# A change to a kernel

A Trainium2 kernel in raw Bass. Each change is traced through the code before it is run; then its result is given, and at the end why.

## The inputs

From the reference program:

~~~python
kernel_name = 'mk_xattn_seq_d4_seqx_r4_45b73f'
~~~

The reference program's inputs, by name, type and shape:

~~~text
x: float32 [8, 512, 256]
ctx_1024: float32 [8, 512, 256]
mask_BxSxS2_bk0: bool [8, 512, 512]
mask_SxS_bk1: bool [512, 512]
L0_xattn_qn_w: float32 [256]
L0_xattn_qn_b: float32 [256]
L0_xattn_cn_w: float32 [256]
L0_xattn_cn_b: float32 [256]
L0_xattn_n2_w: float32 [256]
L0_xattn_n2_b: float32 [256]
L0_xattn_q_w: float32 [256, 256]
L0_xattn_kv_w: float32 [256, 512]
L0_xattn_proj_w: float32 [256, 256]
L0_xattn_proj_b: float32 [256]
L0_xattn_fc1_w: float32 [256, 1024]
L0_xattn_fc1_b: float32 [1024]
L0_xattn_fc2_w: float32 [1024, 256]
L0_xattn_fc2_b: float32 [256]
L1_xattn_ca_qw: float32 [256, 256]
L1_xattn_ca_qb: float32 [256]
L1_xattn_ca_kw: float32 [256, 256]
L1_xattn_ca_kb: float32 [256]
L1_xattn_ca_vw: float32 [256, 256]
L1_xattn_ca_vb: float32 [256]
L1_xattn_ca_ow: float32 [256, 256]
L1_xattn_ca_ob: float32 [256]
L1_xattn_sa_qw: float32 [256, 256]
L1_xattn_sa_qb: float32 [256]
L1_xattn_sa_kw: float32 [256, 256]
L1_xattn_sa_kb: float32 [256]
L1_xattn_sa_vw: float32 [256, 256]
L1_xattn_sa_vb: float32 [256]
L1_xattn_sa_ow: float32 [256, 256]
L1_xattn_sa_ob: float32 [256]
L1_xattn_w1: float32 [256, 1024]
L1_xattn_b1: float32 [1024]
L1_xattn_w2: float32 [1024, 256]
L1_xattn_b2: float32 [256]
L1_xattn_ln1_g: float32 [256]
L1_xattn_ln1_b: float32 [256]
L1_xattn_ln2_g: float32 [256]
L1_xattn_ln2_b: float32 [256]
L1_xattn_ln3_g: float32 [256]
L1_xattn_ln3_b: float32 [256]
L2_xattn_ln1_g: float32 [256]
L2_xattn_ln1_b: float32 [256]
L2_xattn_w_qkv: float32 [768, 256]
L2_xattn_w_prj1: float32 [256, 256]
L2_xattn_b_prj1: float32 [256]
L2_xattn_ln2_g: float32 [256]
L2_xattn_ln2_b: float32 [256]
L2_xattn_w_q: float32 [256, 256]
L2_xattn_w_kv: float32 [512, 256]
L2_xattn_w_prj2: float32 [256, 256]
L2_xattn_b_prj2: float32 [256]
L2_xattn_ln3_g: float32 [256]
L2_xattn_ln3_b: float32 [256]
L2_xattn_w_fc1: float32 [1024, 256]
L2_xattn_b_fc1: float32 [1024]
L2_xattn_w_fc2: float32 [256, 1024]
L2_xattn_b_fc2: float32 [256]
L3_xattn_wq: float32 [256, 1024]
L3_xattn_wk: float32 [256, 1024]
L3_xattn_wv: float32 [256, 1024]
L3_xattn_wo: float32 [1024, 256]
L3_xattn_norm_w: float32 [256]
~~~

## The kernel

This version passes the check below. Parts that the changes do not touch are left out, as marked.

~~~python
from contextlib import ExitStack
import numpy as np
import concourse.bass as bass
from concourse import mybir
P = 128
B = 8
S = 512
D = 256
C = D // P
T = S // P
H = 16
DH = D // H
DL = 64
HL = H * DL
# ... lines 15 to 19 left out
NP = H // 2
PAIRS = B * NP
QC = S // DL
# ... lines 23 to 34 left out
CAUSAL = 3
# ... lines 36 to 42 left out
def uses_at(text):
    return [(int(names[0]), use) for names in (part.split() for part in text.split(",")) for use in names[1:]]
def columns_of(use):
    return slice(HALF * int(use[2]), HALF * (int(use[2]) + 1)) if use[2:] else slice(0, S)
# ... lines 47 to 52 left out
NXT_USES = {True: uses_at("6 x0, 7 x1, 9 q0, 16 k0, 21 q1, 23 k1, 24 m0, 27 v0, 29 v1"),
            False: uses_at("6 x0, 7 x1, 9 q00, 10 q01, 11 k00, 13 k01, 21 q10, 23 q11, 25 k10, 26 m0, 27 k11, 29 v0, 31 v1")}
# ... lines 55 to 60 left out
        last = [(0, 1, 1)] + 3 * [(1, 1, 0)] if out > IN_BLOCK else 4 * [(0, 0, 0)]
# ... lines 62 to 72 left out
class Body:
    def __init__(self, prev, cur, nxt, count_masks=False):
# ... lines 75 to 91 left out
        self.order = {(who, u): i for i, (_, who, u) in enumerate(self.uses)}
    def maxima(self):
        n, steps = LEADS[self.mlp] if self.cur is not None else 2 * STEPS, []
        for i, counts in enumerate(maxima_plan(self.mlp, self.out)):
            if self.cur is None and i < STEPS // 2:
                steps.append(([], [], []))
                continue
            step = []
            for k in counts:
                pairs = range(n, n + k)
                n += k
                step.append([divmod(at, 2 * STEPS) for at in pairs if at < 2 * STEPS or self.nxt is not None])
            steps.append(tuple(step))
# ... lines 105 to 109 left out
def tail_extras(n, kt):
    b, m = divmod(n, NP)
    names = []
    if kt == 0 and n + 2 < PAIRS:
# ... lines 114 to 132 stand in the diff
class Place:
    def __init__(self, body, before, step=0, i=0):
        self.body, self.before, self.step, self.i = body, before, step, i
    def fills(self, who, use):
        return self.i * self.step + (self.before + self.body.order[who, use])
    def start(self):
        return self.i * self.step + self.before
    def named(self, who, begins):
        return [use for _, owner, use in self.body.uses if owner == who and use.startswith(begins)]
# ... lines 142 to 145 left out
def schedule():
    out = [(0, [(Body(None, None, 0), None, None, 0)])]
    for s in range(5):
        out.append((0, [(Body(s - 1 if s else None, s, s), B - 1, 0, 1)]))
        out.append((B // 2 - 1, [(Body(s, s, s), o - 1, o, o + 1) for o in (1, 2)]))
        out.append((0, [(Body(s, s, s + 1 if s < 4 else None, count_masks=s == 1), B - 2, B - 1, 0)]))
    out.append((0, [(Body(4, None, None), B - 1, None, None)]))
    return out
def with_leads(parts):
    bodies = [body for _, part in parts for body, *_ in part]
    for body, after in zip(bodies, bodies[1:]):
        body.out = LEADS[after.mlp]
    return parts
SCHEDULE = with_leads(schedule())
FILLS = sum(len(body.uses) * max(turns, 1) for turns, bodies in SCHEDULE for body, *_ in bodies)
# ... lines 161 to 165 left out
for _s in BIASED:
    VECS[f"kb{_s}"] = C
    for _n in ("q", "k"):
        VECS[f"{_n}0_{_s}"] = VECS[f"{_n}1_{_s}"] = C
VECS["k0"] = VECS["k1"] = VECS["mine0"] = VECS["mine1"] = 1
# ... lines 171 to 201 left out
def build(nc, x, ctx, ctxT, maskB, maskBT, maskS, maskST, vecs, wa, wm1, wm2, w5, eye, tri, triT, out):
    with ExitStack() as stack:
        def sb(name, shape, dt=F32):
            return stack.enter_context(nc.sbuf_tensor(name, shape, dt))
        def ps(name, shape):
            return stack.enter_context(nc.psum_tensor(name, shape, F32))
        def semaphore(name):
            return stack.enter_context(nc.semaphore(name))
        sem = {n: semaphore(n) for n in PER[0]}
        small_full = semaphore("small_full")
        small_read = semaphore("small_read")
        tail_small_full = [semaphore(f"tail_small_full{i}") for i in range(2)]
        tail_small_read = [semaphore(f"tail_small_read{i}") for i in range(2)]
        consts_in = semaphore("consts_in")
        consts_set = semaphore("consts_set")
        qkv_in = semaphore("qkv_in")
        wo_in = semaphore("wo_in")
        wm_in = semaphore("wm_in")
        w5_in = semaphore("w5_in")
        maskS_in = semaphore("maskS_in")
        pensS = semaphore("pensS")
        valid_set = semaphore("valid_set")
        valid_out = semaphore("valid_out")
        valid_in = semaphore("valid_in")
        tail_set = semaphore("tail_set")
        tail_x_in = [semaphore(f"tail_x_in{i}") for i in range(2)]
        tail_c_in = [semaphore(f"tail_c_in{i}") for i in range(2)]
        tail_stats = semaphore("tail_stats")
        tail_moments = semaphore("tail_moments")
        tail_variance = semaphore("tail_variance")
        tail_rstd = semaphore("tail_rstd")
        tail_normed = semaphore("tail_normed")
        tail_s_full = semaphore("tail_s_full")
        tail_s_read = semaphore("tail_s_read")
# ... lines 236 to 242 stand in the diff
            return u.b * PER[u.s][name] + (AHEAD.get(name, 0) + B * sum(PER[i][name] for i in range(u.s)) + k)
        def wait_taken(eng, place, who, use):
            eng.wait_ge(small_read, place.fills(who, use) + 2)
        def walk(eng, run):
            before = 0
            for turns, bodies in SCHEDULE:
                step = sum(len(body.uses) for body, *_ in bodies)
                def one_turn(i, before):
                    for body, *bs in bodies:
                        units = [None if st is None else Unit(st, 2 * i + o if turns else o, o % 2)
                                 for st, o in zip((body.prev, body.cur, body.nxt), bs)]
                        run(Place(body, before, step if turns else 0, i), *units)
                        before += len(body.uses)
                if turns:
                    with eng.Fori(0, turns) as i:
                        one_turn(i, before)
                else:
                    one_turn(0, before)
                before += step * max(turns, 1)
                yield before
            assert before == FILLS
        def tail_bank(name):
            return TAIL_AT[name] % 2
        def tail_fills(name):
            return TAIL_AT[name] // 2
        x_mid = nc.dram_tensor("x_mid", (B, S, D), F32).ap()
        o_mid = nc.dram_tensor("o_mid", (2, G, P, S), F32).ap()
        r_mid = nc.dram_tensor("r_mid", (2, G, 4, S), F32).ap()
        valid_mid = nc.dram_tensor("valid_mid", (1, S), F32).ap()
        xw = sb("xw", [P, T, D])
        xe = sb("xe", [P, T, D])
        xn = sb("xn", [P, T, D])
        hT = sb("hT", [P, C, S])
        cT = sb("cT", [P, C, S])
        gel = sb("gel", [P, FC, S])
        gel_flat = gel[:].rearrange("p m n -> p (m n)")
        stats = sb("stats", [P, 2, T, 6])
        mom = sb("mom", [P, 2, T, 2])
        var = sb("var", [P, 4, T])
        rstd = sb("rstd", [P, 2, T])
# ... lines 283 to 290 stand in the diff
        oN = sb("oN", [P, 4, S])
        sums = sb("sums", [P, DL])
        rsum = sb("rsum", [P, 2, DL])
        nmb4 = sb("nmb4", [P, G, T, P], BF16)
        pens = sb("pens_sb", [P, 3, T * S], BF16)
        log_limit = sb("log_limit", [P, 1])
        valid = sb("valid", [P, S])
        valid64 = sb("valid64", [P, DL])
        vtmp = sb("vtmp", [P, S])
        Wqkv = sb("Wqkv", [P, N_QKV])
        Wo = sb("Wo", [P, N_WO])
        W1 = sb("W1", [P, C, FF])
        W2 = sb("W2", [P, FC, D])
        vec = sb("vec", [P, NVEC])
        v_row = Wqkv[:, 3 * C * D:]
        o_row, z_row = Wo[:, C * D:(C + 1) * D], Wo[:, (C + 1) * D:]
# ... lines 307 to 318 stand in the diff
        oT = out5[:, 1, 0:2 * S].rearrange("p (a n) -> p a n", a=2)
        pensM = [pens[:, 0, :], pens[:, 1, :]]
        pensE = [pens[:, 2, :], out5[:, 1, 6 * S:8 * S].bitcast(BF16)]
        lims = [parts[:, i * T * S:(i + 1) * T * S] for i in range(2)]
        masks = out5[:, 1, 2 * S:4 * S].bitcast(U8).rearrange("p (a n) -> p a n", a=2)
        cw = gel_flat[:, 0:T * D].rearrange("p (t d) -> p t d", t=T)
        cn = gel_flat[:, T * D:2 * T * D].rearrange("p (t d) -> p t d", t=T)
        hM = out5[:, 1, 4 * S:6 * S].rearrange("p (c n) -> p c n", c=C)
        oC, rB = oN[:, 0:C, :], oN[:, C:2 * C, :]
# ... lines 328 to 350 stand in the diff
            return tiles[u.parity if u.s == 0 else 0]
        def rows_of(j):
            return slice(32 * j, 32 * (j + 1))
        psS_both = ps("psS", [P, 2, S])
        psT_all = ps("psT", [P, 4, S])
        psS = [psS_both[:, i, :] for i in range(2)]
        psT = [psT_all[:, i, :] for i in range(4)]
        psO = ps("psO", [P, S])
        small = ps("small", [P, S])
        psO5 = [psO[:], psT[2]]
        tail_small = [small[:], psT[3]]
        block = stack.enter_context(nc.Block())
        @block.sync
        def _(sp):
# ... lines 365 to 372 left out
            def gather_outputs(u):
# ... lines 374 to 376 left out
                sp.dma_start(sums[:], strips[:, :, DH, :].rearrange("g j (q n) -> g j q n", n=DL)).then_inc(sem["sums_in"], 16)
                for c in range(C):
                    for a in range(2):
                        g = 2 * c + a
                        sp.dma_start(oC[DL * a:DL * (a + 1), c, :], strips[g, :, 0:DH, :]).then_inc(sem["o_in"], 16)
            def spread_recips(u):
                sp.wait_ge(sem["recip"], count("recip", u, PER[u.s]["recip"]))
                sp.dma_start(r_mid[u.parity].rearrange("g j (q n) -> (g j q) n", n=DL), rsum[:, 0, :]).then_inc(sem["recip_out"], 16)
                sp.wait_ge(sem["recip_out"], count("recip_out", u, 16))
                for c in range(C):
                    rows = r_mid[u.parity, 2 * c:2 * c + 2].rearrange("a j n -> (a j) n")
                    rows = bass.AP(tensor=rows.tensor, offset=rows.offset, ap=[list(rows.ap[0]), [0, DH], list(rows.ap[1])])
                    sp.dma_start(rB[:, c, :], rows).then_inc(sem["recip_in"], 16)
            def store(place, u):
                dst = tokens(at_row(x_mid, u))
                wait_taken(sp, place, "prev", "z" if u.s in MLP else place.last("prev", "y"))
                sp.dma_start(dst, xe[:]).then_inc(sem["x_out"], 16)
# ... lines 394 to 435 left out
            for dst, src in ((vec[:], vecs), (ident[:], eye), (trif[:, 0], tri), (trif[:, 1], triT)):
                sp.dma_start(dst, src).then_inc(consts_in, 16)
# ... lines 438 to 441 left out
            for n, _ in enumerate(walk(sp, body)):
                s, kind = divmod(n - 1, 3)
                if n >= 1 and s < 5 and kind == 0:
                    if s:
                        sp.wait_ge(sem["x_out"], AHEAD["x_out"] + 16 * B * s)
# ... lines 447 to 454 left out
                if n == 6:
# ... lines 456 to 459 left out
                    sp.dma_start(valid64[:], copies.rearrange("h (q n) -> h q n", n=DL)).then_inc(valid_in, 16)
            sp.wait_ge(sem["x_out"], AHEAD["x_out"] + 16 * B * 5)
            for b in range(B):
# ... lines 463 to 465 left out
                if b >= 2:
                    name = f"k{NP * (b - 1) - 1}"
                    sp.wait_ge(tail_small_full[tail_bank(name)], tail_fills(name) + 1)
                sp.dma_start(c5[b % 2], ctxT[b].rearrange("(c p) n -> p c n", p=P)).then_inc(tail_c_in[b % 2], 16)
                if b == 0:
                    for i, dst in enumerate((Wq5[:], Wk5, Wv5, Wo5)):
                        sp.dma_start(dst, w5[i].rearrange("p (c n) -> p c n", c=NP if i == 3 else C)).then_inc(w5_in, 16)
                if b >= 1:
                    name = f"y{b - 1}_{T - 1}"
                    sp.wait_ge(tail_small_read[tail_bank(name)], tail_fills(name) + 2)
                    sp.dma_start(tokens(out[b - 1]), x5[(b - 1) % 2][:]).then_inc(out_stored, 16)
            name = f"y{B - 1}_{T - 1}"
            sp.wait_ge(tail_small_read[tail_bank(name)], tail_fills(name) + 2)
            sp.dma_start(tokens(out[B - 1]), x5[(B - 1) % 2][:]).then_inc(out_stored, 16)
            sp.wait_ge(out_stored, 16 * B)
        @block.tensor
        def _(pe):
# ... lines 483 to 496 left out
            def max_scores(place, u, i, k, ahead):
                g, qt = divmod(i, T)
# ... lines 499 to 513 left out
            def exp_scores(place, u, i):
                g, kt = divmod(i, T)
                c, a, q = g // 2, g % 2, u.parity
                q0 = kt * P if u.s == CAUSAL else 0
# ... lines 518 to 536 left out
            def outputs(place, u, i):
                g, kt = divmod(i, T)
                q0 = kt * P if u.s == CAUSAL else 0
# ... lines 540 to 550 left out
            def fill(place, who, use, prev, cur, nxt):
                u = {"prev": prev, "cur": cur, "nxt": nxt}[who]
                dst = small
# ... lines 554 to 560 left out
                if kind == "k" and use == place.first(who, "k0") and u.s not in OWN_KEYS and u.s:
# ... lines 562 to 564 left out
                if kind == "q" and use == place.first(who, "q0"):
# ... lines 566 to 570 left out
                if kind in "xch":
                    last = transposes(dst, int(use[1]), cn if kind == "c" else xn)
                elif kind in "qkv":
                    keys = hT if u.s in OWN_KEYS else cT
                    i = int(use[1])
                    if kind == "v":
                        last = token_major(dst, tiles_of(use), keys, C, wv)
                    else:
                        last = projection(dst, wq if kind == "q" else wk, slice(i * P, (i + 1) * P), hT if kind == "q" else keys,
                                          columns_of(use))
                elif kind == "m":
                    for qt in range(T):
                        last = nc.tensor.matmul(dst[:, qt * P:(qt + 1) * P], nmb4[:, int(use[1]), qt, :], identb[:],
                                                start=True, stop=True)
                elif kind == "y":
                    last = token_major(dst, tiles_of(use), oC, C, wo)
                else:
                    for kt in range(T):
                        last = nc.tensor.matmul(dst[:], onesb[:], pensE[0][:, kt * S:(kt + 1) * S], start=kt == 0, stop=kt == T - 1)
                last.then_inc(small_full, 1)
            def hidden(place, u, m):
                if m >= 2:
                    pe.wait_ge(sem["f_read"], count("f_read", u, m - 1))
                for c in range(C):
                    if m == 0:
                        pe.wait_ge(small_read, place.fills("prev", f"h{c}") + 2)
                    last = nc.tensor.matmul(psT[m % 2], W1[:, c, m * P:(m + 1) * P], hM[:, c, :], start=c == 0, stop=c == C - 1)
                last.then_inc(sem["f_full"], 1)
            def from_hidden(place, u, t, part):
                if t == 0 and part == 0:
                    pe.wait_ge(sem["f_read"], count("f_read", u, FC))
                dst = psT[2] if t < 2 else small[:]
                for m in range(FC // 2 * part, FC // 2 * (part + 1)):
                    last = nc.tensor.matmul(dst[:, (t % 2) * D:(t % 2 + 1) * D], gel[:, m, t * P:(t + 1) * P], W2[:, m, :],
                                            start=m == 0, stop=m == FC - 1)
                if t == 1 and part:
                    last.then_inc(sem["z_full"], 1)
                if t == 3 and part:
                    last.then_inc(small_full, 1)
            def mlp(place, u, cur, nxt):
# ... lines 611 to 620 left out
                for t in range(T):
                    for part in range(2):
                        from_hidden(place, u, t, part)
                        maximum_next(FC + 2 * t + part)
            def body(place, prev, cur, nxt):
# ... lines 626 to 629 left out
                for i, (before, beside, after) in enumerate(place.body.maxima()):
                    late = place.body.at(2 * i + 1)
                    long = any(use in ("q0", "q1", "k0", "k1", "w") for _, use in late)
                    after_mlp = place.body.mlp and i == MLP_AFTER + 1
                    maxima(before)
# ... lines 635 to 658 left out
            for n, _ in enumerate(walk(pe, body)):
                s, kind = divmod(n - 1, 3)
# ... lines 661 to 664 left out
            def tail_fill(name):
                bank = tail_bank(name)
                dst = tail_small[bank]
                kind = name[0]
                i, part = (int(k) for k in (name[1:] + "_0").split("_")[:2])
                if kind == "x":
                    pe.wait_ge(tail_normed, i + 1)
                if kind == "q" and i % NP == 0:
                    for c in range(C):
                        done = f"x{i // NP}_{c}"
# ... lines 675 to 682 stand in the diff
                    pe.wait_ge(tail_o_scaled, NP * (i + 1))
                pe.wait_ge(tail_small_read[bank], tail_fills(name) + 1)
                if kind == "x":
                    last = transposes(dst, part, xn)
                elif kind in "qk":
                    b, m = divmod(i, NP)
                    last = projection(dst, Wq5 if kind == "q" else Wk5, slice(m * P, (m + 1) * P), hT if kind == "q" else c5[b % 2])
                elif kind == "v":
                    t, half = divmod(part, 2)
# ... lines 692 to 700 stand in the diff
                else:
                    last = token_major(dst, (part,), o5[i % 2], NP, Wo5)
                last.then_inc(tail_small_full[bank], 1)
            def tail_max_scores(at):
                n, qt = divmod(at, T)
                if qt == 0:
                    for name in (f"q{n}", f"k{n}"):
                        pe.wait_ge(tail_small_read[tail_bank(name)], tail_fills(name) + 2)
# ... lines 709 to 716 stand in the diff
                if kt == 0:
                    name = f"m{n}"
                    pe.wait_ge(tail_small_read[tail_bank(name)], tail_fills(name) + 2)
# ... lines 720 to 752 stand in the diff
                tail_exp_scores(at)
                if at + T + 1 < T * PAIRS:
                    tail_max_scores(at + T + 1)
# ... lines 756 to 764 stand in the diff
            for name in TAIL_END:
                tail_fill(name)
        @block.scalar
        def _(act):
            def exponentials(u, i, nth):
                pair = 1 - nth if u.s in MASKED else nth
                q0 = (i % T) * P if u.s == CAUSAL else 0
# ... lines 772 to 774 left out
                two = slice(2 * pair, 2 * pair + 2)
                nc.scalar.activation(probs[:, i % 2, two, q0:S], psT_all[:, two, q0:S], ACT.Exp, scale=float(DH) ** -0.5)\
                    .then_inc(sem["exp_done"], 1)
            def take_outputs(u, g):
# ... lines 779 to 781 left out
                nc.scalar.activation(oT[:, g % 2, :], psO[:], ACT.Copy).then_inc(sem["o_out"], 1)
            def take(place, who, use, prev, cur, nxt):
# ... lines 784 to 794 left out
                elif kind in "qk":
                    for a in range(2):
                        if u.s in BIASED:
                            bias = v_(f"{kind}{a}_{u.s}", c)
                        else:
                            bias = 0.0 if kind == "q" else v_(f"k{a}")
                        last = nc.scalar.activation((Qf if kind == "q" else Kf)[:, u.parity, a, c, tokens], src[:, tokens], ACT.Identity,
# ... lines 802 to 806 left out
            def maximum_penalties(u):
                return nc.scalar.activation(masking(pensM, u), masks[:, 0, :], ACT.Copy, scale=-BIG)
            def score_penalties(u):
                return nc.scalar.activation(masking(pensE, u), masks[:, 1, :], ACT.Copy, scale=-BIG)
            def limits(u):
                return nc.scalar.activation(masking(lims, u), masks[:, 1, :], ACT.Exp, bias=log_limit[:, 0:1], scale=-2.0 * LOG_LIMIT)
            def gelus(u):
                for m in range(FC):
                    act.wait_ge(sem["f_full"], count("f_full", u, m + 1))
                    nc.scalar.activation(gel[:, m, :], psT[m % 2], ACT.Gelu, bias=v_(f"f{u.s}", m)).then_inc(sem["f_read"], 1)
            def body(place, prev, cur, nxt):
                for slot in range(SLOTS):
                    i, half = divmod(slot, 2)
                    if half == 0 and cur is not None:
# ... lines 821 to 826 left out
                    if half == 0 and i % T == 0 and i and cur is not None:
# ... lines 828 to 838 left out
            nc.scalar.activation(identb[:], ident[:], ACT.Copy)
            nc.scalar.activation(tri_row[:, S - P:S], trif[:, 0], ACT.Copy)
            nc.scalar.activation(trib[:], trif[:], ACT.Copy).then_inc(consts_set, 1)
            for n, _ in enumerate(walk(act, body)):
                if n == 4:
                    act.wait_ge(maskS_in, 32)
                    maximum_penalties(Unit(2, 0, 0))
                    score_penalties(Unit(2, 0, 0))
                    limits(Unit(2, 0, 0)).then_inc(pensS, 1)
# ... lines 848 to 854 stand in the diff
                act.wait_ge(tail_small_full[bank], tail_fills(name) + 1)
# ... lines 856 to 884 stand in the diff
                for t in tiles:
                    last = nc.vector.bn_stats(stats[:, k, t, :], src[:, t, :])
                return last
            def aggregate(k):
# ... lines 889 to 891 left out
            def halves(part):
                return range(2 * part, 2 * part + 2)
            def before_attention(u, src, n, part):
                last = token_moments(0, src, halves(part))
                if part == 0:
# ... lines 897 to 901 left out
            def normalise(k, src, dst, tiles=range(T), centre=True):
                for t in tiles:
                    r = rstd[:, k, t:t + 1]
                    if centre:
                        last = nc.vector.tensor_scalar(dst[:, t, :], src[:, t, :], mom[:, k, t, 0:1], r, ALU.subtract, ALU.mult)
                    else:
                        last = nc.vector.tensor_scalar(dst[:, t, :], src[:, t, :], r, None, ALU.mult)
                return last
            def maximum(u, i, k):
                g, qt = divmod(i, T)
                n = (qt + 1) * P if u.s == CAUSAL else S
                row = MAX_ROW[g % 2] + DL * (1 - k)
                dve.wait_ge(sem["s_full"], count("s_full", u, 2 * i + k + 1))
                if reads(u.s) == 2:
                    penalty = tri_row[:, S - n:S] if u.s == CAUSAL else masking(pensM, u)[:, qt * S:(qt + 1) * S]
# ... lines 917 to 921 left out
                    for e in range(2):
                        at = row + 32 * e
                        nc.vector.tensor_tensor_reduce(junk[:, e, 0:n], psS[e][:, 0:n], penalty, 1.0, -3.0e38,
                                                       ALU.add, ALU.max, nmb4[:, g, qt, at:at + 1]).then_inc(sem["s_read"], 1)
                else:
                    nc.vector.tensor_reduce(nmb4[:, g, qt, row:row + 33:32], psS_both[:, :, 0:n], AX, ALU.max)\
# ... lines 928 to 935 left out
            def take(place, who, use, prev, cur, nxt):
# ... lines 937 to 942 left out
                if kind == "v":
                    for i, t in enumerate(tiles_of(use)):
                        dst = V[:, u.parity, t, :, 0:DH]
                        values = src[:, i * D:(i + 1) * D].rearrange("p (h d) -> p h d", h=H)
                        if u.s in BIASED:
                            last = nc.vector.tensor_tensor(dst, values, v_row.rearrange("p (h d) -> p h d", h=H), ALU.add)
                        else:
                            last = nc.vector.tensor_copy(dst, values)
                elif kind == "h":
                    c = int(use[1])
                    last = nc.vector.tensor_scalar(hM[:, c, :], src[:], v_(f"gm{u.s}", c), v_(f"bm{u.s}", c), ALU.mult, ALU.add)
                elif kind == "m":
                    g = int(use[1])
                    with_max = Qf[:, u.parity, g % 2, g // 2, :]
                    last = nc.vector.tensor_tensor(with_max, with_max, src[:], ALU.subtract)
                elif kind == "y":
# ... lines 959 to 963 left out
                    last = nc.vector.tensor_tensor(xs, xs, values, ALU.add)
                else:
                    last = nc.vector.tensor_scalar(valid[:], src[:], 1.0 / BIG, float(S), ALU.mult, ALU.add)
                last.then_inc(small_read, 1)
                if kind == "w":
                    dve.wait_ge(small_read, place.fills(who, use) + 2)
                    nc.vector.tensor_scalar(vtmp[:], valid[:], 1.0, None, ALU.min).then_inc(valid_set, 1)
                    dve.wait_ge(valid_set, 1)
                    nc.vector.reciprocal(valid[:], vtmp[:]).then_inc(valid_set, 1)
                    dve.wait_ge(valid_set, 2)
                    nc.vector.tensor_tensor(valid[:], valid[:], vtmp[:], ALU.mult).then_inc(valid_set, 1)
            def reciprocals(u):
                dve.wait_ge(sem["sums_in"], count("sums_in", u, 16))
                if u.s != 2:
                    nc.vector.reciprocal(rsum[:, 0, :], sums[:]).then_inc(sem["recip"], 1)
                    return
                nc.vector.reciprocal(rsum[:, 1, :], sums[:]).then_inc(sem["recip"], 1)
                dve.wait_ge(sem["recip"], count("recip", u, 1))
                nc.vector.tensor_tensor(rsum[:, 0, :], rsum[:, 1, :], valid64[:], ALU.mult).then_inc(sem["recip"], 1)
            def take_hidden(place, u, k):
                src = (psT[2], small[:])[k]
# ... lines 985 to 990 left out
                nc.vector.tensor_tensor(xs, xs, src.rearrange("p (t n) -> p t n", t=2), ALU.add)\
# ... lines 992 to 1039 left out
            def body(place, prev, cur, nxt):
# ... lines 1041 to 1044 left out
                for i, (before, beside, after) in enumerate(place.body.maxima()):
# ... lines 1046 to 1048 left out
                    maxima(before)
# ... lines 1050 to 1052 left out
                    maxima(beside)
                    between(place, 2 * i + 1, prev, nxt)
                    for who, use in place.body.at(2 * i + 1):
                        take(place, who, use, prev, cur, nxt)
                    maxima(after)
# ... lines 1058 to 1064 stand in the diff
            nc.vector.memset(nmb4[:], 0.0).then_inc(consts_set, 1)
            nc.vector.memset(scratch[:, 2:3], 0.0).then_inc(sem["x_out"], AHEAD["x_out"])
            nc.vector.memset(scratch[:, 0:1], 0.0).then_inc(small_read, 1)
            for i in range(2):
                nc.vector.memset(scratch[:, i + 4:i + 5], 0.0).then_inc(tail_small_read[i], 1)
            dve.wait_ge(consts_in, 16 * 4)
            dve.wait_ge(consts_set, 3)
            for n, _ in enumerate(walk(dve, body)):
                if n == 5:
                    dve.wait_ge(pensS, 1)
                if n == 7:
                    dve.wait_ge(valid_in, 16)
# ... lines 1077 to 1100 stand in the diff
                nc.vector.tensor_reduce(nmb[n % 2][:, qt, 0:P:DL], psS_both[:], AX, ALU.max, negate=True).then_inc(tail_s_read, 1)
            def tail_moments_of(b):
                dve.wait_ge(tail_x_in[b % 2], 16 * (b // 2 + 1))
                token_moments(0, x5[b % 2], range(T)).then_inc(tail_stats, 1)
                dve.wait_ge(tail_stats, b + 1)
                nc.vector.memset(scratch[:, 3:4], 0.0)
                aggregate(0).then_inc(tail_moments, 1)
            def tail_normalise(b):
                dve.wait_ge(tail_rstd, b + 1)
# ... lines 1110 to 1119 stand in the diff
                tail_take(name)
            for at in range(T + 1):
                tail_maximum(at)
# ... lines 1123 to 1136 stand in the diff
        def _(pool):
            def rsqrt(u, n):
                pool.wait_ge(sem["moments"], count("moments", u, n))
                nc.gpsimd.tensor_tensor(var[:, 0, :], mom[:, 0, :, 1], eps[:, 0, :], ALU.add).then_inc(sem["variance"], 1)
                pool.wait_ge(sem["variance"], count("variance", u, n))
                nc.gpsimd.tensor_tensor(rstd[:, 0, :], var[:, 0, :], mhalf[:], ALU.pow).then_inc(sem["rstd"], 1)
            def rsqrt_mlp(u):
                pool.wait_ge(sem["moments_m"], count("moments_m", u, 1))
                nc.gpsimd.tensor_tensor(var[:, 3, :], mom[:, 1, :, 1], eps[:, 0, :], ALU.add).then_inc(sem["variance_m"], 1)
                pool.wait_ge(sem["variance_m"], count("variance_m", u, 1))
                nc.gpsimd.tensor_tensor(rstd[:, 1, :], var[:, 3, :], mhalf[:], ALU.pow).then_inc(sem["rstd_m"], 1)
            def bias_x(r):
                for t in range(T):
                    last = nc.gpsimd.tensor_tensor(xe[:, t, :], xe[:, t, :], r, ALU.add)
                return last
            def q_low(place, u, c):
                wait_taken(pool, place, "nxt", place.last("nxt", f"q{c}"))
                nc.gpsimd.tensor_tensor(var[:, 1 + c, :], mhalf[:], mhalf[:], ALU.mult)
                nc.gpsimd.tensor_copy(Qb[:, u.parity, :, c, :], Qf[:, u.parity, :, c, :]).then_inc(sem["q_low"], 1)
            def scale(u):
                pool.wait_ge(sem["o_in"], count("o_in", u, 64))
                pool.wait_ge(sem["recip_in"], count("recip_in", u, 32))
                nc.gpsimd.tensor_tensor(oC, oC, rB, ALU.mult).then_inc(sem["o_scaled"], 1)
# ... lines 1160 to 1178 left out
            def tail_rsqrt(b):
                pool.wait_ge(tail_moments, b + 1)
                nc.gpsimd.tensor_tensor(var[:, 1, :], mom[:, 0, :, 0], mom[:, 0, :, 0], ALU.mult).then_inc(tail_variance, 1)
                pool.wait_ge(tail_variance, 3 * b + 1)
                nc.gpsimd.tensor_tensor(var[:, 2, :], mom[:, 0, :, 1], var[:, 1, :], ALU.add).then_inc(tail_variance, 1)
                pool.wait_ge(tail_variance, 3 * b + 2)
# ... lines 1185 to 1199 stand in the diff
            pool.wait_ge(consts_set, 3)
            pool.wait_ge(consts_in, 16 * 4)
# ... lines 1202 to 1213 stand in the diff
def columns(v):
    return v.reshape(-1, P).T
def grouped(w):
    return w.reshape(C, 4, 2, DH, -1).transpose(0, 2, 1, 3, 4).reshape(D, -1)
def one_parity(v, a, at_max):
    rows = np.zeros((D // 32, 32), v.dtype)
    rows[:, DH * a:DH * (a + 1)] = v.reshape(-1, 32)[:, DH * a:DH * (a + 1)]
    rows[:, MAX_ROW[a]] = at_max
    return rows.reshape(D)
def kernel(**inputs):
# ... lines 1224 to 1253 left out
    for e in range(2):
        for i, n in ((1, "ca"), (2, "sa")):
            vectors[f"q{e}_{i}"] = one_parity(L1[f"{n}_qb"], e, 0.0)
            vectors[f"k{e}_{i}"] = one_parity(L1[f"{n}_kb"], e, 1.0)
# ... lines 1258 to 1261 left out
    arrays = {
# ... lines 1263 to 1266 left out
        "wm1": np.stack([in_chunks(w).reshape(P, C, FF) for w, _ in mlps]),
        "wm2": np.stack([in_chunks(w).reshape(P, FC, D) for _, w in mlps]),
# ... lines 1269 to 1274 left out
    out = nc.dram_tensor("out", (B, S, D), F32, kind="ExternalOutput").ap()
# ... lines 1276 to 1278 left out
~~~

## The check

Each version is built for the chip and then run in the instruction-level simulator with its race detector on. The run must end, and the outputs must be finite and agree with the reference within bounds. A version can fail by a data race, a semaphore race, a deadlock, NaN or inf, wrong values, a read of memory that it has not written, or a refusal by the build. The simulator fills memory that was never written with NaN and refuses most reads of bytes that still belong to an earlier tile.

## Change 1, to the kernel above

~~~diff
--- before.py
+++ after.py
@@ -114,19 +114,19 @@
         names.append(f"q{n + 2}")
     if kt == 1 and n + 2 < PAIRS:
         names.append(f"k{n + 2}")
-    if kt == 1 and m == 5 and b + 1 < B:
+    if kt == 3 and m == 5 and b + 1 < B:
         names += [f"x{b + 1}_{c}" for c in range(C)]
-    if kt == 2 and n:
-        names.append(f"s{n - 1}")
     if kt == 3 and n + 1 < PAIRS:
         names.append(f"m{n + 1}")
-    if kt >= 2 and m in (1, 2) and b:
-        names.append(f"y{b - 1}_{2 * m + kt - 4}")
-    if kt >= 2 and 3 <= m < 7 and b + 1 < B:
-        names.append(f"v{b + 1}_{2 * m + kt - 8}")
+    if kt == 3 and 1 <= m < T and b:
+        names += [f"y{b - 1}_{t}" for t in ((0,), (1,), (2, 3))[m - 1]]
+    if kt == 2 and m < T:
+        names.append(f"v{b}_{2 * m + 1}")
+    if kt == 2 and m >= T and b + 1 < B:
+        names.append(f"v{b + 1}_{2 * (m - T)}")
     return names
-TAIL_FIRST = [f"x0_{c}" for c in range(C)] + ["q0", "k0", "q1", "k1"] + [f"v0_{i}" for i in range(2 * T)] + ["m0"]
-TAIL_END = [f"s{PAIRS - 1}"] + [f"y{B - 1}_{t}" for t in range(T)]
+TAIL_FIRST = [f"x0_{c}" for c in range(C)] + ["q0", "k0", "q1", "k1"] + [f"v0_{2 * t}" for t in range(T)] + ["m0"]
+TAIL_END = [f"y{B - 1}_{t}" for t in range(T)]
 TAIL = TAIL_FIRST + [name for at in range(PAIRS * T) for name in tail_extras(*divmod(at, T))] + TAIL_END
 TAIL_AT = {name: i for i, name in enumerate(TAIL)}
 assert len(TAIL_AT) == len(TAIL)
@@ -236,7 +236,9 @@
         tail_st_full = semaphore("tail_st_full")
         tail_exp_done = semaphore("tail_exp_done")
         tail_pv_done = semaphore("tail_pv_done")
-        tail_summed = semaphore("tail_summed")
+        tail_o_out = semaphore("tail_o_out")
+        tail_sums_out = semaphore("tail_sums_out")
+        tail_recip = semaphore("tail_recip")
         tail_o_scaled = semaphore("tail_o_scaled")
         out_stored = semaphore("out_stored")
         def count(name, u, k):
@@ -283,8 +285,8 @@
         eps = sb("eps", [P, 2, T])
         mhalf = sb("mhalf", [P, T])
         scratch = sb("scratch", [P, 16])
-        parts = sb("parts", [P, 8 * S + P], BF16)
-        low5 = sb("low5", [P, 2, 8 * S])
+        parts = sb("parts", [P, 8 * S], BF16)
+        low5 = sb("low5", [P, 2 * 8 * S])
         out5 = sb("out5", [P, 2, 8 * S])
         V = sb("V", [P, 2, T, H, 32])
         probs = sb("probs", [P, 2, 4, S])
@@ -307,12 +309,11 @@
         ident = sb("ident", [P, P])
         identb = sb("identb", [P, P], BF16)
         onesb = sb("onesb", [P, P], BF16)
-        onesf = sb("onesf", [P, DL])
         trib = sb("trib", [P, 2, P], BF16)
         tri_row = sb("tri_row", [P, S], BF16)
         trif = probs[:, 0, 0, 0:2 * P].rearrange("p (a n) -> p a n", a=2)
-        Qf = low5[:, 0].rearrange("p (u a c n) -> p u a c n", u=2, a=2, c=C)
-        Kf = low5[:, 1].rearrange("p (u a c n) -> p u a c n", u=2, a=2, c=C)
+        Qf = low5[:, 0:8 * S].rearrange("p (u a c n) -> p u a c n", u=2, a=2, c=C)
+        Kf = low5[:, 8 * S:16 * S].rearrange("p (u a c n) -> p u a c n", u=2, a=2, c=C)
         Qb = out5[:, 0, 0:4 * S].bitcast(BF16).rearrange("p (u a c n) -> p u a c n", u=2, a=2, c=C)
         Kb = out5[:, 0, 4 * S:6 * S].bitcast(BF16).rearrange("p (u c n) -> p u c n", u=2, c=C)
         junk = out5[:, 0, 6 * S:8 * S].rearrange("p (a n) -> p a n", a=2)
@@ -328,23 +329,29 @@
         Wq5, Wk5 = W1, W2[:].rearrange("p a b -> p (a b)").rearrange("p (c n) -> p c n", c=C)
         Wv5 = pens[:, 0:2].rearrange("p a b -> p (a b)").bitcast(F32).rearrange("p (c n) -> p c n", c=C)
         Wo5 = gel_flat[:, 0:NP * D].rearrange("p (m n) -> p m n", m=NP)
-        V5 = [low5[:, i].rearrange("p (t n) -> p t n", t=T) for i in range(2)]
+        V5 = low5[:, 0:T * NP * 3 * DL].rearrange("p (t m n) -> p t m n", t=T, m=NP)
         o5 = [out5[:, i].rearrange("p (m n) -> p m n", m=NP) for i in range(2)]
         P5 = [probs[:].rearrange("p a j n -> p (a j) n")[:, 2 * i:2 * i + 2, :] for i in range(T)]
-        pacc = [oN[:, 2 * i:2 * i + 2, :] for i in range(2)]
+        o_raw, o_sum = ([oN[:, 2 * k + i, :] for i in range(2)] for k in range(2))
         V_flat = V[:].rearrange("p a t h d -> p (a t h d)")
-        Q5 = [V_flat[:, i * S:(i + 1) * S] for i in range(3)]
-        K5 = [V_flat[:, i * S:(i + 1) * S] for i in range(3, 6)]
+        of_heads = [V_flat[:, i * S:(i + 1) * S] for i in range(8)] + [gel_flat[:, i * S:(i + 1) * S] for i in range(4, 8)]
+        K5 = [of_heads[2 * i:2 * i + 2] for i in range(3)]
+        Q5 = [of_heads[2 * i + 6:2 * i + 8] for i in range(3)]
         qb5 = [parts[:, i * S:(i + 1) * S] for i in range(2)]
         kb5 = [parts[:, i * S:(i + 1) * S] for i in range(2, 4)]
-        mrows = [parts[:, i * S:(i + 1) * S] for i in range(4, 6)]
         nmb_flat = parts[:, 6 * S:8 * S]
         nmb = [nmb_flat[:, i * S:(i + 1) * S].rearrange("p (t n) -> p t n", t=T) for i in range(2)]
-        pick_max = parts[:, 8 * S:8 * S + P]
         x5 = [xw, xe]
         c5 = [cT[:], Wqkv[:, 0:C * S].rearrange("p (c n) -> p c n", c=C)]
         wq, wk, wv = (Wqkv[:, i * C * D:(i + 1) * C * D].rearrange("p (c n) -> p c n", c=C) for i in range(3))
         wo = Wo[:, 0:C * D].rearrange("p (c n) -> p c n", c=C)
+        def rows5(j):
+            return slice(DL * j, DL * (j + 1))
+        def with_ones(kt, h):
+            return V5[:, kt, h // 2, DL * (h % 2):DL * (h % 2 + 2)]
+        def pairs5(kt, half):
+            at = V5[:, kt, 4 * half:4 * half + 4, :].rearrange("p m (a n) -> p m a n", a=3)
+            return at[:, :, 0:3:2, :]
         def v_(name, i=0):
             return vec[:, VCOL[name] + i:VCOL[name] + i + 1]
         def masking(tiles, u):
@@ -675,8 +682,6 @@
                         pe.wait_ge(tail_small_read[tail_bank(done)], tail_fills(done) + 2)
                 if kind in "kv":
                     pe.wait_ge(tail_c_in[(i // NP if kind == "k" else i) % 2], 16 * ((i // NP if kind == "k" else i) // 2 + 1))
-                if kind == "s":
-                    pe.wait_ge(tail_summed, 3 * i + 3)
                 if kind == "m":
                     pe.wait_ge(tail_s_read, T * (i + 1))
                 if kind == "y":
@@ -692,9 +697,6 @@
                     for c in range(C):
                         last = nc.tensor.matmul(dst, c5[i % 2][:, c, t * P:(t + 1) * P], Wv5[:, c, half * S:(half + 1) * S],
                                                 start=c == 0, stop=c == C - 1)
-                elif kind == "s":
-                    for j in range(2):
-                        last = nc.tensor.matmul(dst[DL * j:DL * (j + 1), :], onesf[:], pacc[i % 2][:, j, :], start=True, stop=True)
                 elif kind == "m":
                     for qt in range(T):
                         last = nc.tensor.matmul(dst[:, qt * P:(qt + 1) * P], nmb[i % 2][:, qt, :], identb[:], start=True, stop=True)
@@ -709,8 +711,8 @@
                 if at:
                     pe.wait_ge(tail_s_read, at)
                 for j in range(2):
-                    rows = slice(DL * j, DL * (j + 1))
-                    last = nc.tensor.matmul(psS[j], qb5[n % 2][rows, qt * P:(qt + 1) * P], kb5[n % 2][rows, :], start=True, stop=True)
+                    rows = rows5(j)
+                    last = nc.tensor.matmul(psS[1 - j], qb5[n % 2][rows, qt * P:(qt + 1) * P], kb5[n % 2][rows, :], start=True, stop=True)
                 last.then_inc(tail_s_full, 1)
             def tail_exp_scores(at):
                 n, kt = divmod(at, T)
@@ -720,33 +722,28 @@
                 if at:
                     pe.wait_ge(tail_exp_done, at)
                 for j in range(2):
-                    rows = slice(DL * j, DL * (j + 1))
-                    nc.tensor.matmul(psT[j], K5[n % 3][rows, kt * P:(kt + 1) * P], Q5[n % 3][rows, :], start=True, stop=False)
-                for j in range(2):
-                    rows = slice(DL * j, DL * (j + 1))
-                    last = nc.tensor.matmul(psT[j], pick_max[rows, :], mrows[n % 2][rows, :], start=False, stop=True)
+                    last = nc.tensor.matmul(psT[j], K5[n % 3][j][:, kt * P:(kt + 1) * P], Q5[n % 3][j], start=True, stop=True)
                 last.then_inc(tail_st_full, 1)
             def tail_outputs(at):
                 n, kt = divmod(at, T)
                 b, m = divmod(n, NP)
                 pe.wait_ge(tail_exp_done, at + 1)
-                if kt == 0 and n >= 2:
-                    pe.wait_ge(tail_o_scaled, n - 1)
+                if kt == 0 and n:
+                    pe.wait_ge(tail_o_out, n)
+                    pe.wait_ge(tail_sums_out, n)
                 for j in range(2):
-                    h = 2 * m + j
-                    last = nc.tensor.matmul(psO5[n % 2][DL * j:DL * (j + 1), :], V5[b % 2][:, kt, h * DL:(h + 1) * DL],
-                                            P5[kt][:, j, :], start=kt == 0, stop=kt == T - 1)
+                    last = nc.tensor.matmul(psO5[j], with_ones(kt, 2 * m + j), P5[kt][:, j, :], start=kt == 0, stop=kt == T - 1)
                 last.then_inc(tail_pv_done, 1)
             pe.wait_ge(w5_in, 16 * 4)
             pe.wait_ge(small_read, FILLS + 1)
-            pe.wait_ge(tail_set, 2)
+            pe.wait_ge(tail_set, 3)
             for name in TAIL_FIRST[:-1]:
                 tail_fill(name)
             for at in range(T + 1):
                 tail_max_scores(at)
             tail_fill(TAIL_FIRST[-1])
-            for i in range(2 * T):
-                name = f"v0_{i}"
+            for t in range(T):
+                name = f"v0_{2 * t}"
                 pe.wait_ge(tail_small_read[tail_bank(name)], tail_fills(name) + 2)
             for at in range(T * PAIRS):
                 n, kt = divmod(at, T)
@@ -756,9 +753,10 @@
                 for name in tail_extras(n, kt):
                     tail_fill(name)
                 if at:
-                    if at % (T * NP) == 1:
-                        for i in range(2 * T):
-                            name = f"v{n // NP}_{i}"
+                    if at > 1 and at % (T * T) == 1:
+                        half = at // (T * T) % 2
+                        for t in range(T):
+                            name = f"v{n // NP}_{2 * t + half}"
                             pe.wait_ge(tail_small_read[tail_bank(name)], tail_fills(name) + 2)
                     tail_outputs(at - 1)
             tail_outputs(T * PAIRS - 1)
@@ -848,7 +846,7 @@
             def tail_take(name):
                 kind = name[0]
                 i, part = (int(k) for k in (name[1:] + "_0").split("_")[:2])
-                if kind in "sy" or (kind == "v" and part % 2):
+                if kind == "y" or (kind == "v" and part % 2):
                     return
                 bank = tail_bank(name)
                 src = tail_small[bank]
@@ -856,29 +854,45 @@
                 if kind == "x":
                     last = nc.scalar.activation(hT[:, part, :], src[:], ACT.Copy, scale=v_("g5", part))
                 elif kind == "q":
-                    nc.scalar.activation(Q5[i % 3], src[:], ACT.Copy)
+                    for j in range(2):
+                        nc.scalar.activation(Q5[i % 3][j][rows5(j)], src[rows5(j)], ACT.Copy)
                     last = nc.scalar.activation(qb5[i % 2], src[:], ACT.Copy)
                 elif kind == "k":
-                    nc.scalar.activation(K5[i % 3], src[:], ACT.Copy)
+                    for j in range(2):
+                        nc.scalar.activation(K5[i % 3][j][rows5(j)], src[rows5(j)], ACT.Copy)
                     last = nc.scalar.activation(kb5[i % 2], src[:], ACT.Copy)
                 elif kind == "v":
-                    last = nc.scalar.activation(V5[i % 2][:, part // 2, 0:S], src[:], ACT.Copy)
+                    if i:
+                        act.wait_ge(tail_pv_done, T * (NP * i - T))
+                    last = nc.scalar.activation(pairs5(part // 2, 0), src[:].rearrange("p (m a n) -> p m a n", m=4, a=2), ACT.Copy)
                 else:
-                    last = nc.scalar.activation(mrows[i % 2], src[:], ACT.Copy)
+                    for j in range(2):
+                        last = nc.scalar.activation(Q5[i % 3][j][rows5(1 - j)], src[rows5(1 - j)], ACT.Copy)
                 last.then_inc(tail_small_read[bank], 1)
             def tail_exponentials(at):
                 n, kt = divmod(at, T)
                 act.wait_ge(tail_st_full, at + 1)
                 if n:
                     act.wait_ge(tail_pv_done, at - T + 1)
-                    act.wait_ge(tail_summed, 3 * (n - 1) + max(kt, 1))
                 nc.scalar.activation(P5[kt], psT_all[:, 0:2, :], ACT.Exp).then_inc(tail_exp_done, 1)
+            def tail_sums(n):
+                act.wait_ge(tail_pv_done, T * (n + 1))
+                if n >= 2:
+                    act.wait_ge(tail_recip, n - 1)
+                for j in range(2):
+                    last = nc.scalar.activation(o_sum[n % 2][rows5(j)], psO5[j][rows5(1 - j)], ACT.Copy)
+                last.then_inc(tail_sums_out, 1)
+            act.wait_ge(tail_set, 3)
             for name in TAIL_FIRST:
                 tail_take(name)
             for at in range(T * PAIRS):
+                n, kt = divmod(at, T)
                 tail_exponentials(at)
-                for name in tail_extras(*divmod(at, T)):
+                for name in tail_extras(n, kt):
                     tail_take(name)
+                if kt == 0 and n:
+                    tail_sums(n - 1)
+            tail_sums(PAIRS - 1)
         @block.vector
         def _(dve):
             def token_moments(k, src, tiles):
@@ -1058,7 +1072,6 @@
                     if place.body.mlp and i == MLP_AFTER:
                         mlp(place, prev, cur, nxt)
             nc.vector.memset(V[:], 1.0)
-            nc.vector.memset(onesf[:], 1.0)
             nc.vector.memset(onesb[:], 1.0)
             nc.vector.memset(tri_row[:, 0:S - P], 0.0)
             nc.vector.memset(log_limit[:], LOG_LIMIT)
@@ -1077,24 +1090,34 @@
             def tail_take(name):
                 kind = name[0]
                 i, part = (int(k) for k in (name[1:] + "_0").split("_")[:2])
-                if kind not in "svy" or (kind == "v" and part % 2 == 0):
+                if kind not in "vy" or (kind == "v" and part % 2 == 0):
                     return
                 bank = tail_bank(name)
                 src = tail_small[bank]
                 dve.wait_ge(tail_small_full[bank], tail_fills(name) + 1)
                 if kind == "v":
-                    nc.vector.tensor_copy(V5[i % 2][:, part // 2, S:2 * S], src[:]).then_inc(tail_small_read[bank], 1)
-                elif kind == "y":
+                    if i:
+                        dve.wait_ge(tail_pv_done, T * NP * i)
+                    nc.vector.tensor_copy(pairs5(part // 2, 1), src[:].rearrange("p (m a n) -> p m a n", m=4, a=2)).then_inc(tail_small_read[bank], 1)
+                else:
                     xs = x5[i % 2][:, part, :]
                     nc.vector.tensor_tensor(xs, xs, src[:, 0:D], ALU.add).then_inc(tail_small_read[bank], 1)
-                else:
-                    b, m = divmod(i, NP)
-                    if i:
-                        dve.wait_ge(tail_o_scaled, i)
-                    nc.vector.reciprocal(vtmp[:], src[:]).then_inc(tail_small_read[bank], 1)
-                    dve.wait_ge(tail_small_read[bank], tail_fills(name) + 2)
-                    dve.wait_ge(tail_pv_done, T * (i + 1))
-                    nc.vector.tensor_tensor(o5[b % 2][:, m, :], psO5[i % 2], vtmp[:], ALU.mult).then_inc(tail_o_scaled, 1)
+            def tail_take_outputs(n):
+                dve.wait_ge(tail_pv_done, T * (n + 1))
+                if n >= 2:
+                    dve.wait_ge(tail_o_scaled, n - 1)
+                for j in range(2):
+                    last = nc.vector.tensor_copy(o_raw[n % 2][rows5(j)], psO5[j][rows5(j)])
+                last.then_inc(tail_o_out, 1)
+            def tail_scale(n):
+                b, m = divmod(n, NP)
+                dve.wait_ge(tail_sums_out, n + 1)
+                if n:
+                    dve.wait_ge(tail_o_scaled, n)
+                nc.vector.reciprocal(vtmp[:], o_sum[n % 2]).then_inc(tail_recip, 1)
+                dve.wait_ge(tail_recip, n + 1)
+                dve.wait_ge(tail_o_out, n + 1)
+                nc.vector.tensor_tensor(o5[b % 2][:, m, :], o_raw[n % 2], vtmp[:], ALU.mult).then_inc(tail_o_scaled, 1)
             def tail_maximum(at):
                 n, qt = divmod(at, T)
                 dve.wait_ge(tail_s_full, at + 1)
@@ -1110,10 +1133,16 @@
                 normalise(0, x5[b % 2], xn, centre=False).then_inc(tail_normed, 1)
             dve.wait_ge(sem["x_out"], AHEAD["x_out"] + 16 * B * 5)
             nc.vector.memset(nmb_flat, 0.0)
-            nc.vector.memset(pick_max, 0.0).then_inc(tail_set, 1)
-            dve.wait_ge(tail_set, 1)
-            nc.vector.memset(parts[0:1, 8 * S:8 * S + P], 1.0)
-            nc.vector.memset(parts[DL:DL + 1, 8 * S:8 * S + P], 1.0).then_inc(tail_set, 1)
+            nc.vector.memset(V5[:, :, :, DL:2 * DL], 1.0).then_inc(tail_set, 1)
+            for i in range(3):
+                for j in range(2):
+                    last = nc.vector.memset(K5[i][j][rows5(1 - j)], 0.0)
+            last.then_inc(tail_set, 1)
+            dve.wait_ge(tail_set, 2)
+            for i in range(3):
+                for j in range(2):
+                    last = nc.vector.memset(K5[i][j][DL * (1 - j):DL * (1 - j) + 1], 1.0)
+            last.then_inc(tail_set, 1)
             tail_moments_of(0)
             tail_normalise(0)
             for name in TAIL_FIRST:
@@ -1123,14 +1152,20 @@
             for at in range(T * PAIRS):
                 n, kt = divmod(at, T)
                 b, m = divmod(n, NP)
+                if kt == 1 and n:
+                    tail_take_outputs(n - 1)
                 if at + T + 1 < T * PAIRS:
                     tail_maximum(at + T + 1)
                 for name in tail_extras(n, kt):
                     tail_take(name)
-                if m == 4 and kt == 0 and b + 1 < B:
+                if kt == 2 and n:
+                    tail_scale(n - 1)
+                if m == 5 and kt == 0 and b + 1 < B:
                     tail_moments_of(b + 1)
-                if m == 4 and kt == 2 and b + 1 < B:
+                if m == 5 and kt == 2 and b + 1 < B:
                     tail_normalise(b + 1)
+            tail_take_outputs(PAIRS - 1)
+            tail_scale(PAIRS - 1)
             for name in TAIL_END:
                 tail_take(name)
         @block.gpsimd
@@ -1185,15 +1220,6 @@
                 nc.gpsimd.tensor_tensor(var[:, 0, :], var[:, 2, :], eps[:, 1, :], ALU.add).then_inc(tail_variance, 1)
                 pool.wait_ge(tail_variance, 3 * b + 3)
                 nc.gpsimd.tensor_tensor(rstd[:, 0, :], var[:, 0, :], mhalf[:], ALU.pow).then_inc(tail_rstd, 1)
-            def tail_sum(n, kt):
-                pool.wait_ge(tail_exp_done, T * n + kt + 1)
-                if kt == 1 and n >= 2:
-                    name = f"s{n - 2}"
-                    pool.wait_ge(tail_small_full[tail_bank(name)], tail_fills(name) + 1)
-                if kt > 1:
-                    pool.wait_ge(tail_summed, 3 * n + kt - 1)
-                before = P5[0] if kt == 1 else pacc[n % 2]
-                nc.gpsimd.tensor_tensor(pacc[n % 2], before, P5[kt], ALU.add).then_inc(tail_summed, 1)
             nc.gpsimd.memset(eps[:, 0, :], LN_EPS)
             nc.gpsimd.memset(eps[:, 1, :], RMS_EPS)
             nc.gpsimd.memset(mhalf[:], -0.5).then_inc(consts_set, 1)
@@ -1202,12 +1228,8 @@
             for _ in walk(pool, body):
                 pass
             tail_rsqrt(0)
-            for n in range(PAIRS):
-                b, m = divmod(n, NP)
-                for kt in range(1, T):
-                    if m == 4 and kt == 1 and b + 1 < B:
-                        tail_rsqrt(b + 1)
-                    tail_sum(n, kt)
+            for b in range(1, B):
+                tail_rsqrt(b)
 def in_chunks(w):
     k, n = w.shape
     return w.reshape(k // P, P, n).transpose(1, 0, 2).reshape(P, -1)
~~~

### Trace

1. Hunks in order.
- `tail_extras`: x to kt 3 of m 5; s dropped; y to kt 3 of m 1..3; odd v in its own batch; even v one batch ahead.
- Semaphores: `tail_summed` out; `tail_o_out`, `tail_sums_out`, `tail_recip` in.
- Buffers: `parts` smaller, `low5` flat, `onesf` gone, one `V5` with ones between heads, `o_raw`/`o_sum` in `oN`, per-head `K5`/`Q5` in V and `gel`.
- PE: s fill gone, `psS[1 - j]`, one 128-row score matmul, 128-column output matmul, new v waits.
- ACT: split q/k/m copies, v wait, `tail_sums`.
- DVE: `tail_take_outputs`, `tail_scale`, new memsets, moments at m 5.
- Pool: `tail_sum` gone.

2. Names. For every b, m<4 of batch b gives `v{b}_1,3,5,7`; m>=4 of batch b-1 gives `v{b}_0,2,4,6`; batch 0's even ones are in `TAIL_FIRST`. Each y appears once: m 1 gives 0, m 2 gives 1, m 3 gives 2 and 3, and `TAIL_END` holds the last batch. All engines iterate the same lists, so bank and fill numbers agree.

3. Sizes. `V5` uses 4*8*192 = 6144 of `low5`'s 8192 floats. V has 2*4*16*32 = 4096 floats, eight pieces of 512. `Wq5` stands on W1, shaped C by FF, and `slice(m * P, ...)` reaches 1024, so FF is at least 1024 and `gel` at least 4096 floats. Pieces 4..7 fit, above `Wo5` (0..2047). `lims` ends at 4096, the new width of `parts`. SBUF use shrinks.

4. Values of the scores. Head 0's max score goes to `psS[1]`, so `nmb[..., 0:P:DL]` puts its negated max in column 64. The m fill turns that into row 64, copied to `Q5[..][0][rows5(1)]`. `K5[i][0]` has 1.0 at partition 64 and 0 at 65..127. Head 1 mirrors this with partition 0. The other m rows are zero through `memset(nmb_flat, 0.0)`. The shift therefore matches its head and cancels in the division.

5. Values of the outputs. `with_ones(kt, 2m)` is columns 0:128 (V, ones), giving rows 0..63 output and 64..127 sums. The odd head takes 64:192 (ones, V), the reverse. `o_raw[rows5(j)]` takes `psO5[j][rows5(j)]` and `o_sum[rows5(j)]` takes `psO5[j][rows5(1 - j)]`. Both fill all 128 partitions in the head order the y weights had before. `pairs5` leaves gaps 64:128 untouched, and these hold the 1.0 memset. Its `0:3:2` selects pieces 0 and 2.

6. Can initialization be late? DVE first waits for `x_out` at its full count, so V, Q, K and `gel` of the main part are finished through the PE results that led to the stores. It then memsets V5's ones and K5's zeros, waits `tail_set` 2 before overlaying the 1.0 rows, and raises 3. PE and ACT each wait 3 before touching these buffers. DVE needs nothing from ACT's tail work before that point, so the added ACT wait makes no cycle.

7. Does m's split write leave `Q5` partly unwritten? `tail_exp_scores` at kt 0 waits for m{n}'s read; ACT took q{n} and k{n} earlier on its strict FIFO. Slot reuse: q{n+2} is taken at iteration 4n, and its slot served pair n-1, last read by PE at 4n-1, before the q fill. m{n+1} at 4n+3 writes a slot last read by pair n-2. Ordered by `tail_small_full`.

8. PSUM output reuse, now both banks per pair. For n=1, PE iteration 5 runs `tail_outputs(4)` and waits `tail_o_out` 1 and `tail_sums_out` 1. ACT does `tail_sums(0)` in iteration 4 after `tail_pv_done` 4, which PE produces in its iteration 4. DVE does `tail_take_outputs(0)` at the start of iteration 5 on the same count. Neither needs PE iteration 5. For n=63, both happen at iterations 256 minus 4 and 3 for pair 62, and the pair-63 calls follow the loops.

9. Do ACT and DVE collide? They may read one bank together, but for j=0 DVE reads partitions 0..63 and ACT 64..127; j=1 is the reverse. The Trainium skill's PSUM page states that collisions go by bank and 32-partition quadrant, and different quadrants are clean. The engines could overlap on different j too: still the same split per bank.

10. SBUF reuse of the staging. `tail_sums(n)` waits `tail_recip` n-1, the reciprocal of pair n-2, same slot. `tail_take_outputs(n)` waits `tail_o_scaled` n-1, its multiply. `tail_scale(n)` waits `tail_o_scaled` n before rewriting `vtmp`, `tail_recip` n+1 before reading it, and `tail_o_out` n+1 for `o_raw`. Each counter has one incrementing engine.

11. Single V5 is the largest risk. For batch 1, even v writes at pairs 4..7: ACT waits `tail_pv_done` 4*(8-4)=16, all outputs of pairs 0..3, the only readers of half 0. PE is past that at iteration 16, while v1_0 is filled at iteration 18. Odd v1 is written from iteration 34: DVE waits 32, all of batch 0. Readers: at 17, half is 1 and `v0_1..7` are awaited; at 33, half is 0 and `v1_0..6`; at 49, half is 1 with n//8=1. At 241, n=60 gives batch 7, half 1. The first half of batch 0 is awaited before the loop.

12. Does the late odd v read an overwritten c5? SP's load for b+2 waits for k{8b+7}, filled at pair 8b+5, after v{b}_7 at pair 8b+3; PE matmuls complete in program order. The load for b+1 follows y{b-1}_3 (pair 3 kt 3), and its first v use is pair 4 kt 2. Lines 463 to 465 are left out; y{b-1} itself needs neither load and y{b-1}_3 stands before that first v use in program order, so the printed lines form no cycle through the context load.

13. y and x. y{b-1}_0 comes at pair 8b+1 kt 3, wanting `tail_o_scaled` 8b, made at pair 8b kt 2. The final y wants 64, made by `tail_scale(63)` before DVE's `TAIL_END`. x{b+1} needs normalise at kt 2 of m 5 and is filled at kt 3; hT's last old reader q{8b+7} was filled at kt 0, and q{8b+8} waits both x reads. Pool only waits `tail_moments` and its own `tail_variance`. DVE rewrites `mom` after it waited the previous `tail_rstd`.

14. Removed blocks: the `tail_summed` and Pool sum waits guarded `pacc` and Pool's reads of P5, which are gone. P5 reuse keeps `tail_pv_done` at-T+1. m{n+1} wants `tail_s_read` 4n+8, reached by DVE's `tail_maximum(4n+7)` in iteration 4n+2. New operands are legal: at most one PSUM input on DVE, starts at 0 or 64, 512 fp32 per output.

15. Forecast: no fault traced. The riskiest access is the even v write into the single `V5`, closed by `act.wait_ge(tail_pv_done, T * (NP * i - T))`. Next is the shared-bank read in step 9, closed by disjoint quadrants. A pass is expected.

Verdict before the run: it passes the check (chance of passing: 88 in 100).

### Result

The version passed the check. It also gave the right result on a Trainium2 chip.

## Why change 1 passed

A near version deadlocked:

~~~text
DeadlockException: Deadlock detected!
simulate(): machine quiescent with 26 timeline(s) still parked — deadlock:
  core 0 I-1071: parked on SemWait { wait: SyncWait { sync_type: semaphore, id: 141, ant_name: Some("tail_small_read0"), wait_mode: sem_ge_imm, wait_value: Some(36), wait_reg: None }, receive_overhead_ns: 0 }
  core 0 I-12508: parked on SemWait { wait: SyncWait { sync_type: semaphore, id: 169, ant_name: Some("tail_o_out"), wait_mode: sem_ge_imm, wait_value: Some(12), wait_reg: None }, receive_overhead_ns: 12 }
[cut]
~~~

From that version to this one:

~~~diff
--- before.py
+++ after.py
@@ -115,10 +115,10 @@
     if kt == 1 and n + 2 < PAIRS:
         names.append(f"k{n + 2}")
-    if kt == 1 and m == 5 and b + 1 < B:
+    if kt == 3 and m == 5 and b + 1 < B:
         names += [f"x{b + 1}_{c}" for c in range(C)]
     if kt == 3 and n + 1 < PAIRS:
         names.append(f"m{n + 1}")
-    if kt == 3 and 1 <= m <= T and b:
-        names.append(f"y{b - 1}_{m - 1}")
+    if kt == 3 and 1 <= m < T and b:
+        names += [f"y{b - 1}_{t}" for t in ((0,), (1,), (2, 3))[m - 1]]
     if kt == 2 and m < T:
         names.append(f"v{b}_{2 * m + 1}")
@@ -1161,7 +1161,7 @@
                 if kt == 2 and n:
                     tail_scale(n - 1)
-                if m == 4 and kt == 0 and b + 1 < B:
+                if m == 5 and kt == 0 and b + 1 < B:
                     tail_moments_of(b + 1)
-                if m == 4 and kt == 2 and b + 1 < B:
+                if m == 5 and kt == 2 and b + 1 < B:
                     tail_normalise(b + 1)
             tail_take_outputs(PAIRS - 1)
~~~

The tightest place is the batch handover. On its queue SP passes the wait for `y{b - 1}_{T - 1}`, then stores `out[b - 1]`, and only then starts the next turn, which loads context (and `x5`, in left-out lines) for batch b+1. So y{b-1}_3 must be filled and taken before any engine blocks on those loads. Here `((0,), (1,), (2, 3))[m - 1]` puts it at pair 8b+3, kt 3. The first need of the new context is v{b+1}_0 at pair 8b+4, kt 2; `tail_moments_of(b + 1)` comes at pair 8b+5, kt 0.

The near version put y0_3 at pair 12, kt 3, and DVE's moments for batch 2 at pair 12, kt 0. Counting its names gives y0_3 index 68: bank 0, fill 34, so SP waits for 36, matching `tail_small_read0` 36. PE waits for `tail_o_out` 12, which DVE raises only in iteration 49, behind its moments. The message does not name engines or show DVE's wait, but the counts fit only this cycle among the printed lines. PE's v2_0 at pair 12, kt 2 would close a second cycle through the context load. With that one, moving the moments alone would not suffice. The rule comes from the code: each engine waits in its program order.

The trace in hindsight. The forecast was right. Step 12 was decisive: the b+1 load follows y{b-1}_3 at pair 3, kt 3, before its first v use at pair 4, kt 2. It did not set the other consumer, DVE's `tail_x_in` wait in `tail_moments_of(b + 1)`, against SP's wait for y{b-1}_3; step 13 traced only normalise to x. That was the cycle the near version met first. Step 15 instead named the `V5` write as riskiest, a sound check but not the tight one. Step 12's note on lines 463 to 465 rests on left-out lines; SP's printed order bounds it. The pass settles for the simulator, and the right result on the chip supports, the staging, shared banks and V5 reuse.

To carry over. When a change moves the last result of one batch later or the first use of the next batch earlier, find the loading queue's wait that sits ahead of the store and the next load, and check on every compute engine that the awaited result comes before the first wait on that load.
